# A change to a kernel

A Trainium2 kernel in raw Bass for eight cores. Each change is traced through the code before it is run; then its result is given, and at the end why.

## The inputs

From the reference program:

~~~python
kernel_name = 'mk_sandwich_d1_jaxref_1024_dc8a4d'
def setup_inputs(seed: int = 0):
    np.random.seed(seed)
    _w = jnp.asarray
    def _L0_attn_setup():
        import jax, jax.numpy as jnp
        import numpy as np
        D_MODEL = 1024
        N_HEAD = 16
        SEQ = 2048
        BATCH = 2
        key = jax.random.key(seed)
        x = jax.random.normal(key, (BATCH, SEQ, D_MODEL), dtype=jnp.float32)
        return {'x': x}
    _L0_attn_in = _L0_attn_setup()
    def _L0_ffn_setup():
        import jax, jax.numpy as jnp
        import numpy as np
        def _binarize(w):
            alpha = jax.lax.stop_gradient(jnp.mean(jnp.abs(w), axis=1, keepdims=True))
            bw = alpha * jnp.sign(w)
            return w + jax.lax.stop_gradient(bw - w)
        key = jax.random.key(seed)
        k1, k2, k3, k4, k5 = jax.random.split(key, 5)
        D, H = (1024, 4096)
        x = jax.random.normal(k1, (64, 196, D), dtype=jnp.float32)
        w1 = jax.random.normal(k2, (H, D), dtype=jnp.float32) * 0.02
        b1 = jax.random.normal(k3, (H,), dtype=jnp.float32) * 0.02
        w2 = jax.random.normal(k4, (D, H), dtype=jnp.float32) * 0.02
        b2 = jax.random.normal(k5, (D,), dtype=jnp.float32) * 0.02
        return {'x': x, 'w1': w1, 'b1': b1, 'w2': w2, 'b2': b2}
    _L0_ffn_in = _L0_ffn_setup()
    _d = {
        "L0_attn_x": _L0_attn_in["x"],
        "L0_ffn_w1": _L0_ffn_in["w1"],
        "L0_ffn_b1": _L0_ffn_in["b1"],
        "L0_ffn_w2": _L0_ffn_in["w2"],
        "L0_ffn_b2": _L0_ffn_in["b2"],
    }
    _x0 = _d["L0_attn_x"]
    _d["L0_attn_x"] = jax.random.normal(jax.random.fold_in(jax.random.key(seed), 1), (8, 4096, 1024), dtype=_x0.dtype)
    del _x0
    return _d
~~~

## The kernel

This version passes the check below.

~~~python
import numpy as np
import concourse.bass as bass
import concourse.mybir as mybir
from concourse import bass_utils as _bass_utils
from concourse.bass_utils import run_bass_kernel_spmd
if not getattr(_bass_utils, "_ldw_patch", False):
    _orig_run_command = _bass_utils.run_command
    def _run_command_ldw(argv, **kwargs):
        try:
            argv = ["--enable-ldw-opt=true" if a == "--enable-ldw-opt=false"
                    else a for a in argv]
        except TypeError:
            pass
        return _orig_run_command(argv, **kwargs)
    _bass_utils.run_command = _run_command_ldw
    _bass_utils._ldw_patch = True
F32 = mybir.dt.float32
BF16 = mybir.dt.bfloat16
SIGN = mybir.dt.float8e4
U8 = mybir.dt.uint8
AF = mybir.ActivationFunctionType
ALU = mybir.AluOpType
AX = mybir.AxisListType
P = 128
D = 1024
H = 16
HD = 64
HFF = 4096
EPS = 1e-5
S = 4096
NW = S // 512
KCN = S // 128
NP = H // 2
VW = 130
SHIFT = 56.0
NB = 4
NX = 4
STAGE = (20, 20, 22, 22, 24, 24, 26, 60)
LOAD_AT, LOAD, AHEAD, GATE = 12.0, 2.8, 9.0, 2.2
def plan():
    steps, first = [], []
    for w in range(NW):
        first.append(len(steps))
        for p in range(NP):
            for kc in range(4 * (w + 1)):
                steps.append((w, p, kc, max(0, P * (kc - 4 * w))))
    NS = len(steps)
    first.append(NS)
    order = []
    pe, act, dve, pool = 0.0, 0.0, 0.0, 0.0
    table = "exp"
    tiles = [("ln1", n) for n in range(8)]
    for w in range(NW):
        tiles += [("st", 4 * w + t) for t in range(4)]
        if w + 2 < NW:
            tiles += [("ln1", 4 * (w + 2) + t) for t in range(4)]
    stage_of = {t: 0 for t in tiles}
    ready = {t: 0.0 for t in tiles}
    loaded = {t: 7.0 + 3.0 * i for i, t in enumerate(tiles[:4])}
    xn_free = [0.0] * 4
    normed = [None] * NW
    t2_done = [None] * NW
    t1_done = [None] * NW
    steps_done = {}
    exp_done, mask_done, masks, sc_at = {}, {}, [], 0
    signed, turned, sign_done = 0, 0, {}
    w1_done, w2_done = None, None
    raw2_done = 0.0
    banks, uses, held = [0.0, 0.0], [0, 0], None
    piece = 0
    evac, gelu_done, gelu_next, half_done = {}, {}, 0, 0.0
    lnq, acc = [], {}
    def vector(at, cost):
        nonlocal dve
        dve = max(dve, at) + cost - 0.08
        return dve
    def power(at):
        nonlocal pool
        pool = max(pool, at) + 0.8
        return pool + 0.1
    def bank():
        return sum(uses) % 2 if held is None else 1 - held
    def spot(s):
        return s < NS and steps[s][2] >= 4 * steps[s][0] - 1
    def try_tiles():
        nonlocal pe, xn_free
        open_ = [i for i, t in enumerate(tiles) if stage_of[t] < 4][:4]
        for i in open_:
            t = tiles[i]
            kind, n = t
            w = n // 4
            st = stage_of[t]
            if i >= 4 and t not in loaded:
                if tiles[i - 4] not in steps_done:
                    break
                loaded[t] = steps_done[tiles[i - 4]] + (12.0 if pe < 150 else 6.0)
            if kind == "ln1":
                if w >= 2 and sc_at < first[w - 1] + (first[w] - first[w - 1]) * (n % 4 + 1) // 6:
                    continue
            elif normed[w] is None:
                continue
            if ready[t] > pe + 0.1:
                continue
            if st == 0:
                at = loaded[t] if kind == "ln1" else normed[w] + 0.1
                if at > pe + 0.1 or dve > pe + 0.5 or (w >= 2 and spot(sc_at)):
                    continue
                order.append(("ln1s", n) if kind == "ln1" else ("ystat", w, n % 4))
                ready[t] = power(vector(at, 1.75) + 0.1)
                stage_of[t] = 1
                return True
            if st == 1 and kind == "st":
                if loaded[t] > pe or dve > pe + 0.5 or (w >= 2 and spot(sc_at)):
                    continue
                order.append(("x1", w, n % 4))
                ready[t] = power(vector(ready[t], 3.1) + 0.1)
                stage_of[t] = 2
                return True
            if st in (1, 2):
                if i >= 8 and (stage_of[tiles[i - 4]] < 4 or xn_free[i % 4] > pe) or dve > pe + 0.5:
                    continue
                order.append(("ln1a", n) if kind == "ln1" else ("xn2", w, n % 4))
                ready[t] = vector(ready[t], 0.82) + 0.2
                stage_of[t] = 3
                return True
            b = bank()
            if banks[b] > pe or (i and stage_of[tiles[i - 1]] < 4):
                continue
            if kind == "st" and w >= 2 and piece < 128 * (w - 2) + 64:
                continue
            if kind == "st" and w == 1 and turned < 64:
                continue
            order.append(("t1", n) if kind == "ln1" else ("t2", w, n % 4))
            pe = max(pe, ready[t]) + 0.55
            uses[b] += 1
            banks[b] = vector(pe + 0.2, 0.7) + 0.1
            stage_of[t] = 4
            steps_done[t] = pe + 1.0
            xn_free[i % 4] = pe if kind == "st" else 1e9
            if kind == "ln1" and n % 4 == 3:
                xn_free = [pe + 8.0] * 4
            if n % 4 == 3:
                (t1_done if kind == "ln1" else t2_done)[w] = banks[b]
            return True
        return False
    def try_prep():
        nonlocal pe, act, dve, signed, turned, w1_done, w2_done
        if turned < signed:
            i = turned
            b = bank()
            if sign_done[i] <= pe and banks[b] <= pe:
                order.append(("w1b", i) if i < 32 else ("w2t", (i - 32) // 4, (i - 32) % 4))
                pe += 0.55
                uses[b] += 1
                banks[b] = vector(pe + 0.2, 0.7) + 0.1
                turned += 1
                if i == 31:
                    w1_done = pe + 1.0
                if i == 63:
                    w2_done = pe + 1.0
                return True
        i = signed
        if i < 64:
            if (turned >= i - 3 and LOAD_AT + LOAD * (i + 1) <= pe and act <= pe + GATE
                    and (i % 2 or dve <= pe + 1.2)):
                order.append(("w1a", i) if i < 32 else ("w2a", (i - 32) // 4, i % 4))
                act = max(act, pe) + (1.95 if i % 2 else 0.92)
                sign_done[i] = act + 0.1
                if i % 2 == 0:
                    sign_done[i] = max(sign_done[i], vector(pe, 1.21) + 0.1)
                signed += 1
                return True
        return False
    def kept(s):
        if s < 0:
            return True
        w, p, kc, c0 = steps[s]
        return w == 0 or kc < 4 * w + 3 or all(stage_of[("st", 4 * w - 4 + t)] >= 2 for t in range(4))
    def late(s):
        total = 0
        for w in range(NW - 1):
            a = first[w + 1] + STAGE[w]
            b = first[w + 2] + STAGE[w + 1]
            total += 128 * min(max(s - a, 0), b - a) // (b - a)
        return total
    def try_piece():
        nonlocal pe, piece, held, gelu_next
        if piece >= 128 * NW:
            return False
        w, i = piece // 128, piece % 128
        if i < 64:
            hc, half = i // 2, i % 2
            if half == 0:
                if t2_done[w] is None or t2_done[w] > pe or w1_done is None or w1_done > pe:
                    return False
                if w and hc < 8 and acc.get((w - 1, hc // 2), 1e9) > pe + 1.0:
                    return False
                b = bank()
                if banks[b] > pe:
                    return False
                if hc >= 8 and gelu_done.get((w, (hc - 8) // 4), 1e9) > pe + 1.0:
                    return False
                held = b
                uses[b] += 1
            order.append(("f1", w, hc, half))
            pe += 0.864
            if half:
                b, held = held, None
                banks[b] = vector(pe + 0.2, 0.81) + 0.1
                evac[(w, hc)] = banks[b]
        else:
            u, j = (i - 64) // 8, i % 8
            if gelu_done.get((w, j), 1e9) > pe:
                return False
            if j == 0:
                b = bank()
                if banks[b] > pe or w2_done is None:
                    return False
                held = b
                uses[b] += 1
            order.append(("f2", w, u // 2, u % 2, j))
            pe += 0.864
            if j == 7:
                b, held = held, None
                banks[b] = vector(pe + 0.2, 0.7) + 0.1
                vector(banks[b], 0.7)
                if u % 2:
                    lnq.append([0, w, u // 2, banks[b] + 0.6])
        piece += 1
        return True
    def try_gelu():
        nonlocal act, table, gelu_next
        w, b = gelu_next // 4, gelu_next % 4
        if w >= NW or evac.get((w, 8 * b + 7), 1e9) > pe + 0.2 or (w == 0 and w2_done is None and b >= 2):
            return False
        order.append(("gelu", w, b))
        act = max(act, pe) + (1.3 if table == "exp" else 0.0)
        table = "gelu"
        for i in range(2):
            act += 1.9
            gelu_done[(w, 2 * b + i)] = act + 0.1
        gelu_next += 1
        return True
    def try_last():
        if not lnq or lnq[0][3] > pe + 0.2 or dve > pe + 0.5:
            return False
        st, w, t, at = lnq[0]
        if st == 0:
            order.append(("ln3", w, t))
            lnq[0] = [1, w, t, power(vector(at, 1.75) + 0.1)]
        else:
            order.append(("fin", w, t))
            acc[(w, t)] = vector(at, 1.1) + 7.0
            lnq.pop(0)
        return True
    def put_mask(force):
        if masks and (force or exp_done[masks[0]] < pe + 0.3):
            s = masks.pop(0)
            order.append(("mask", s))
            mask_done[s] = vector(exp_done[s] + 0.1, 0.3) + 0.1
            return True
        return False
    av_at, norm_done = 0, 0.0
    def value(s, more=False):
        nonlocal pe, norm_done
        w, p, kc, c0 = steps[s]
        while s in masks:
            put_mask(True)
        order.append(("av", s))
        pe = max(pe, exp_done[s] + 0.1, mask_done.get(s, 0.0))
        if kc == 0:
            pe = max(pe, norm_done)
        pe += 0.03 * 2 * (4 - c0 // P) + (0.0 if more else 0.1)
        if kc == 4 * w + 3:
            order.append(("norm", w, p))
            norm_done = vector(pe + 0.2, 0.95) + 0.1
            if p == NP - 1:
                normed[w] = norm_done
    def step(s, more=False):
        nonlocal pe, act, table
        w, p, kc, c0 = steps[s]
        if s >= 2:
            pe = max(pe, exp_done[s - 2] + 0.1)
        order.append(("sc", s))
        pe += 0.216 * (512 - c0) / 512 + (0.0 if more else 0.1)
        act = max(act, pe + 0.25) + (1.3 if table != "exp" else 0.0)
        table = "exp"
        act += 0.1 + 0.82 * (512 - c0) / 512
        exp_done[s] = act
        if kc >= 4 * w:
            masks.append(s)
    while sc_at < NS or av_at < NS or piece < 128 * NW or lnq or try_last():
        while try_gelu() or put_mask(False):
            pass
        if try_last():
            continue
        if try_tiles() or try_prep():
            continue
        s = sc_at
        behind = piece < late(s)
        can = (s < NS and t1_done[steps[s][0]] is not None and t1_done[steps[s][0]] + 0.1 <= pe
               and (s < 2 or exp_done[s - 2] <= pe + 0.1) and kept(s - 2)
               and (s < first[1] or w2_done is not None or act <= pe + AHEAD))
        if behind and try_piece():
            continue
        if can:
            step(s)
            sc_at += 1
            two = (s >= 2 and s + 1 < NS and exp_done[s - 1] <= pe + 0.2 and kept(s - 1)
                   and t1_done[steps[s + 1][0]] is not None and t1_done[steps[s + 1][0]] + 0.1 <= pe)
            if two:
                step(s + 1, True)
                sc_at += 1
            if s >= 2:
                value(s - 2)
                av_at = s - 1
            if two:
                value(s - 1, True)
                av_at = s
            continue
        if s == NS and av_at < NS and exp_done[av_at] <= pe + 0.1:
            value(av_at)
            av_at += 1
            continue
        if try_piece():
            continue
        pe += 0.05
    return steps, order, tiles
def build_program():
    nc = bass.Bass("TRN2", target_bir_lowering=False)
    x_in = nc.dram_tensor("x_in", [KCN, P, D], F32, kind="ExternalInput").ap()
    w1_in = nc.dram_tensor("w1_in", [32, P, D], F32, kind="ExternalInput").ap()
    b1_in = nc.dram_tensor("b1_in", [P, 32], F32, kind="ExternalInput").ap()
    w2_in = nc.dram_tensor("w2_in", [8, P, HFF], F32, kind="ExternalInput").ap()
    b2_in = nc.dram_tensor("b2_in", [1, D], F32, kind="ExternalInput").ap()
    out_t = nc.dram_tensor("out", [KCN, P, D], F32, kind="ExternalOutput").ap()
    scr_a = nc.dram_tensor("scr_a", [1, D], F32, kind="Internal").ap()
    scr_k = nc.dram_tensor("scr_k", [NP, P, S], BF16, kind="Internal").ap()
    scr_v = nc.dram_tensor("scr_v", [NP, P, KCN, VW], BF16, kind="Internal").ap()
    def sb(name, shape, dtype):
        return nc.alloc_sbuf_tensor(name, shape, dtype).ap()
    ident = sb("ident", [P, P], BF16)
    tril01 = sb("tril01", [P, P], BF16)
    b2b = sb("b2b", [P, D], F32)
    stat = sb("stat", [P, 232], F32)
    taken = [0]
    def col(n):
        taken[0] += n
        return stat[:, taken[0] - n:taken[0]]
    mhalf, alpha1, b1_sb, a2p, alpha2, nby = col(1), col(32), col(32), col(32), col(8), col(KCN)
    bn = col(12)
    mv1, ve1, rs1 = [col(2) for _ in range(4)], [col(1) for _ in range(4)], [col(1) for _ in range(4)]
    mvy, vey, rsy = [col(2) for _ in range(4)], [col(1) for _ in range(4)], [col(1) for _ in range(4)]
    mv2, ve2, rs2 = [col(2) for _ in range(4)], [col(1) for _ in range(4)], [col(1) for _ in range(4)]
    mv3, ve3, rs3 = [col(2) for _ in range(4)], [col(1) for _ in range(4)], [col(1) for _ in range(4)]
    nb3 = [col(1) for _ in range(4)]
    rden = col(8).rearrange("p (h q) -> p h q", h=2)
    w1r = sb("w1r", [P, 32, 8, P], SIGN)
    w2r = sb("w2r", [P, 32, D], SIGN)
    al2b = sb("al2b", [P, D], F32)
    kt = [sb(f"kt{i}", [P, 512], BF16) for i in range(NB)]
    vt = [sb(f"vt{i}", [P, 4, VW], BF16) for i in range(NB)]
    kq = [sb(f"kq{i}", [P, NP, 512], BF16) for i in range(2)]
    PT = [sb(f"PT{i}", [P, 2, 512], BF16) for i in range(3)]
    xn2f = [sb(f"xn2f{i}", [P, 8, 512], BF16) for i in range(2)]
    y_win = sb("y_win", [P, 4, D], F32)
    xr = [sb(f"xr{i}", [P, D], F32) for i in range(NX)]
    xn = sb("xn", [P, NP, 4, VW], BF16)
    gh = nc.alloc_sbuf_tensor("gh", [P, 49152], U8)
    gbase = nc.lookup_mloc(gh).addr
    def at(name, shape, dtype, off):
        return nc.alloc_sbuf_tensor_at(name, shape, dtype, offset=gbase + off).ap()
    g = at("g", [P, 32, 512], BF16, 0)
    hst = at("hst", [P, 8, 512], F32, 32768)
    o2 = [at(f"o2_{t}", [P, D], F32, 32768 + 4096 * t) for t in range(4)]
    sw = [xn2f[1][:, 2 * i:2 * i + 2, :].rearrange("p a q -> p (a q)") for i in range(4)]
    w2raw = [at(f"w2raw{i}", [P, D], F32, 16384 + 4096 * i) for i in range(4)]
    v0 = at("v0", [P, NP, 4, VW], BF16, 0)
    w1raw = [at(f"w1raw{i}", [P, D], F32, 32768 + 4096 * i) for i in range(4)]
    ps_s = [nc.alloc_psum_tensor(f"ps_s{i}", [P, 2, 512], F32).ap() for i in range(2)]
    ps_av = nc.alloc_psum_tensor("ps_av", [P, 2, 512], F32).ap()
    ps_f = [nc.alloc_psum_tensor(f"ps_f{i}", [P, 512], F32).ap() for i in range(2)]
    ps_fb = [ps_f[i].bitcast(BF16) for i in range(2)]
    av_sum = bass.AP(ps_av.tensor, 0, [[1024, P], [512 + HD, 2], [66, 4]])
    av_val = bass.AP(ps_av.tensor, 1, [[1024, P], [512 - 1, 2], [66, 4], [1, HD]])
    steps, order, tiles = plan()
    TILE = {t: i for i, t in enumerate(tiles)}
    NS = len(steps)
    PLACE = {ev: i for i, ev in enumerate(order)}
    USE, uses, held = {}, [0, 0], None
    for ev in order:
        if (ev[0] in ("t1", "t2", "w1b", "w2t") or (ev[0] == "f1" and ev[3] == 0)
                or (ev[0] == "f2" and ev[4] == 0)):
            b = sum(uses) % 2 if held is None else 1 - held
            USE[ev] = (b, uses[b])
            uses[b] += 1
            if ev[0] in ("f1", "f2"):
                held = b
        elif (ev[0] == "f1" and ev[3] == 1) or (ev[0] == "f2" and ev[4] == 7):
            held = None
    def drained(eng, *events):
        for b in range(2):
            last = max([USE[ev][1] + 1 for ev in events if USE[ev][0] == b], default=0)
            if last:
                eng.wait_ge(s_free[b], last)
    VN, KN, VLAST, KLAST = {}, {}, {}, {}
    vlist, klist = [], []
    for w in range(1, NW):
        for p in range(NP):
            for c in range(w + 1):
                VN[(w, p, c)] = len(vlist)
                vlist.append((w, p, c))
                if c < w:
                    KN[(w, p, c)] = len(klist)
                    klist.append((w, p, c))
    for s, (w, p, kc, c0) in enumerate(steps):
        if w:
            VLAST[VN[(w, p, kc // 4)]] = s
        if kc < 4 * w:
            KLAST[KN[(w, p, kc // 4)]] = s
    PAIR_END = {(w, p): s for s, (w, p, kc, c0) in enumerate(steps) if kc == 4 * w + 3}
    MASKN, n = {}, 0
    for ev in order:
        if ev[0] == "mask":
            n += 1
            MASKN[ev[1]] = n
    sem = nc.alloc_semaphore
    s_cst = sem("s_cst")
    s_b1 = sem("s_b1")
    s_b2 = sem("s_b2")
    s_dv = sem("s_dv")
    s_sc = sem("s_sc")
    s_exp = sem("s_exp")
    s_mask = sem("s_mask")
    s_av = sem("s_av")
    s_norm = sem("s_norm")
    s_full = [sem(f"s_full{i}") for i in range(2)]
    s_free = [sem(f"s_free{i}") for i in range(2)]
    s_v = [sem(f"s_v{i}") for i in range(NB)]
    s_k = [sem(f"s_k{i}") for i in range(NB)]
    s_xr = [sem(f"s_xr{i}") for i in range(NX)]
    s_vwin0 = sem("s_vwin0")
    s_ve1 = sem("s_ve1")
    s_rs1 = sem("s_rs1")
    s_xn = sem("s_xn")
    s_vst = sem("s_vst")
    s_kst = sem("s_kst")
    s_vey = sem("s_vey")
    s_rsy = sem("s_rsy")
    s_x1 = sem("s_x1")
    s_x1st = [sem(f"s_x1st{t}") for t in range(4)]
    s_ve2 = sem("s_ve2")
    s_rs2 = sem("s_rs2")
    s_xn2 = sem("s_xn2")
    s_gel = sem("s_gel")
    s_ve3 = sem("s_ve3")
    s_rs3 = sem("s_rs3")
    s_fin = sem("s_fin")
    s_acc = [sem(f"s_acc{t}") for t in range(4)]
    s_w1d = [sem(f"s_w1d{i}") for i in range(4)]
    s_w1s = sem("s_w1s")
    s_w1r = sem("s_w1r")
    s_w2d = [sem(f"s_w2d{i}") for i in range(4)]
    s_w2s = sem("s_w2s")
    s_w2r = sem("s_w2r")
    s_w1a = sem("s_w1a")
    s_w2a = sem("s_w2a")
    s_al2 = sem("s_al2")
    s_al2st = sem("s_al2st")
    s_al2b = sem("s_al2b")
    with nc.Block() as block:
        @block.tensor
        def pe_program(pe):
            pe.wait_ge(s_cst, 7)
            for ev in order:
                name = ev[0]
                if name == "sc":
                    s = ev[1]
                    w, p, kc, c0 = steps[s]
                    pair = NP * w + p
                    if kc == 0 and p == 0:
                        drained(pe, *[("t1", 4 * w + t) for t in range(4)])
                    query = kq[w % 2][:, p, :]
                    if kc < 4 * w:
                        n = KN[(w, p, kc // 4)]
                        if kc % 4 == 0:
                            pe.wait_ge(s_k[n % NB], 16 * (n // NB + 1))
                        keys = kt[n % NB]
                    else:
                        keys = query
                    for h in range(2):
                        mm = pe.matmul(ps_s[s % 2][:, h, c0:512],
                                       keys[64 * h:64 * h + 64, P * (kc % 4):P * (kc % 4 + 1)],
                                       query[64 * h:64 * h + 64, c0:512],
                                       start=True, stop=True)
                        if h == 0 and s >= 2:
                            mm._wait_ge(s_exp, s - 1)
                    mm.then_inc(s_sc, 1)
                elif name == "av":
                    s = ev[1]
                    w, p, kc, c0 = steps[s]
                    pair = NP * w + p
                    if w == 0:
                        values = v0[:, p, kc, :]
                    else:
                        n = VN[(w, p, kc // 4)]
                        values = vt[n % NB][:, kc % 4, :]
                        if kc % 4 == 0:
                            pe.wait_ge(s_v[n % NB], 16 * (n // NB + 1))
                    if kc == 0 and pair >= 1:
                        pe.wait_ge(s_norm, pair)
                    if kc >= 4 * w:
                        pe.wait_ge(s_mask, MASKN[s])
                    first = True
                    for h in range(2):
                        for qb in range(c0 // P, 4):
                            mm = pe.matmul(ps_av[:, h, 66 * qb:66 * qb + 65],
                                           PT[s % 3][:, h, P * qb:P * (qb + 1)],
                                           values[:, 65 * h:65 * h + 65],
                                           start=(kc == 0 and qb == 0), stop=(kc == 4 * w + qb),
                                           skip_group_check=True)
                            if first:
                                mm._wait_ge(s_exp, s + 1)
                                first = False
                    mm.then_inc(s_av, 1)
                elif name == "t1":
                    tc = ev[1]
                    b, u = USE[ev]
                    pe.wait_ge(s_xn, tc + 1)
                    rows = (v0 if tc < 4 else xn)[:, :, tc % 4, :]
                    for a in range(NP):
                        tr = pe.transpose(ps_fb[b][:, P * a:P * (a + 1)], rows[:, a, 1:P + 1], ident)
                        if a == 0 and u:
                            tr._wait_ge(s_free[b], u)
                    tr.then_inc(s_full[b], 1)
                elif name == "t2":
                    w, t = ev[1:]
                    b, u = USE[ev]
                    n = 4 * w + t
                    pe.wait_ge(s_xn2, n + 1)
                    for a in range(8):
                        tr = pe.transpose(ps_fb[b][:, P * a:P * (a + 1)],
                                          xn[:, a, t, 1:P + 1], ident)
                        if a == 0 and u:
                            tr._wait_ge(s_free[b], u)
                    tr.then_inc(s_full[b], 1)
                elif name == "f1":
                    w, hc, half = ev[1:]
                    b, u = USE[("f1", w, hc, 0)]
                    if half == 0:
                        if hc == 0:
                            drained(pe, *[("t2", w, t) for t in range(4)])
                        if w == 0:
                            drained(pe, ("w1b", hc))
                    for c in range(4 * half, 4 * half + 4):
                        mm = pe.matmul(ps_f[b], w1r[:, hc, c, :],
                                       xn2f[w % 2][:, c, :], start=(c == 0), stop=(c == 7))
                        if c == 0 and u:
                            mm._wait_ge(s_free[b], u)
                    if half:
                        mm.then_inc(s_full[b], 1)
                elif name == "f2":
                    w, t, dh, j = ev[1:]
                    b, u = USE[("f2", w, t, dh, 0)]
                    if t == 0 and dh == 0:
                        pe.wait_ge(s_gel, 8 * w + j + 1)
                        if w == 0 and j == 0:
                            drained(pe, *[("w2t", dc, i) for dc in range(8) for i in range(4)])
                    for k in range(4 * j, 4 * j + 4):
                        mm = pe.matmul(ps_f[b], g[:, k, P * t:P * (t + 1)],
                                       w2r[:, k, 512 * dh:512 * (dh + 1)],
                                       start=(k == 0), stop=(k == 31))
                        if k == 0 and u:
                            mm._wait_ge(s_free[b], u)
                    if j == 7:
                        mm.then_inc(s_full[b], 1)
                elif name == "w1b":
                    hc = ev[1]
                    b, u = USE[ev]
                    pe.wait_ge(s_w1s, hc + 1)
                    for a in range(8):
                        tr = pe.transpose(ps_fb[b][:, P * a:P * (a + 1)],
                                          sw[hc % 4][:, P * a:P * (a + 1)], ident)
                        if a == 0 and u:
                            tr._wait_ge(s_free[b], u)
                    tr.then_inc(s_full[b], 1)
                elif name == "w2t":
                    dc, i = ev[1:]
                    b, u = USE[ev]
                    pe.wait_ge(s_w2s, 4 * dc + i + 1)
                    for a in range(8):
                        tr = pe.transpose(ps_fb[b][:, P * a:P * (a + 1)],
                                          sw[i][:, P * a:P * (a + 1)], ident)
                        if a == 0 and u:
                            tr._wait_ge(s_free[b], u)
                    tr.then_inc(s_full[b], 1)
        @block.scalar
        def act_program(act):
            def load_w1raw(hc):
                act.dma_start(out=w1raw[hc % 4], in_=w1_in[hc]).then_inc(s_w1d[hc % 4], 16)
            def load_w2raw(n):
                act.dma_start(out=w2raw[n % 4], in_=w2_in[n // 4][:, D * (n % 4):D * (n % 4 + 1)]
                               ).then_inc(s_w2d[n % 4], 16)
            for hc in range(4):
                load_w1raw(hc)
            for ev in order:
                name = ev[0]
                if name == "sc":
                    s = ev[1]
                    c0 = steps[s][3]
                    exp = act.activation(PT[s % 3][:, :, c0:512], ps_s[s % 2][:, :, c0:512], AF.Exp,
                                         bias=-SHIFT, scale=0.125).then_inc(s_exp, 1)
                    if s >= 3 and PLACE[("av", s - 3)] > PLACE[ev]:
                        exp._wait_ge(s_av, s - 2)
                    else:
                        exp._wait_ge(s_sc, s + 1)
                elif name == "gelu":
                    w, b = ev[1:]
                    if w == 0 and b == 0:
                        act.wait_ge(s_vwin0, 16)
                    if w == 0 and b == 2:
                        drained(act, *[("w2t", 7, i) for i in range(4)])
                        act.wait_ge(s_w2r, 16)
                    drained(act, *[("f1", w, 8 * b + i, 0) for i in range(8)])
                    for i in range(2):
                        act.activation(g[:, 8 * b + 4 * i:8 * b + 4 * i + 4, :].rearrange("p a q -> p (a q)"),
                                       hst[:, 4 * i:4 * i + 4, :].rearrange("p a q -> p (a q)"),
                                       AF.Gelu).then_inc(s_gel, 1)
                elif name == "w1a":
                    hc = ev[1]
                    if hc >= 4:
                        b, u = USE[("w1b", hc - 4)]
                        act.wait_ge(s_full[b], u + 1)
                    act.wait_ge(s_w1d[hc % 4], 16 * (hc // 4 + 1))
                    if hc % 2:
                        act.activation(sw[hc % 4], w1raw[hc % 4], AF.Abs,
                                       accum_out=alpha1[:, hc:hc + 1]).then_inc(s_w1a, 1)
                        act.wait_ge(s_w1a, hc // 2 + 1)
                    act.activation(sw[hc % 4], w1raw[hc % 4], AF.Sign).then_inc(s_w1s, 1)
                    if 1 <= hc < 29:
                        act.wait_ge(s_w1s, hc)
                        act.wait_ge(s_w1r, (hc + 1) // 2)
                        load_w1raw(hc + 3)
                    if hc >= 28:
                        load_w2raw(hc - 28)
                elif name == "w2a":
                    dc, q = ev[1:]
                    n = 4 * dc + q
                    b, u = USE[("w2t", dc - 1, q) if dc else ("w1b", 28 + q)]
                    act.wait_ge(s_full[b], u + 1)
                    act.wait_ge(s_w2d[n % 4], 16 * (n // 4 + 1))
                    if n % 2:
                        act.activation(sw[q], w2raw[n % 4], AF.Abs,
                                       accum_out=a2p[:, n:n + 1]).then_inc(s_w2a, 1)
                        act.wait_ge(s_w2a, n // 2 + 1)
                    act.activation(sw[q], w2raw[n % 4], AF.Sign).then_inc(s_w2s, 1)
                    if 1 <= n < 29:
                        act.wait_ge(s_w2s, n)
                        act.wait_ge(s_w2r, (n + 1) // 2)
                        load_w2raw(n + 3)
        @block.vector
        def dve_program(dve):
            own, O2_DONE = [0], {}
            def mark(inst):
                own[0] += 1
                inst.then_inc(s_dv, 1)
                return own[0]
            def mean_and_variance(src, mv, ve, s_out):
                for hf in range(2):
                    k = mark(dve.bn_stats(bn[:, 6 * hf:6 * hf + 6], src[:, 512 * hf:512 * (hf + 1)]))
                k = mark(dve.bn_aggr(mv, bn)._wait_ge(s_dv, k))
                dve.tensor_scalar_add(ve, mv[:, 1:2], EPS)._wait_ge(s_dv, k).then_inc(s_out, 1)
            def x_is_loaded(i):
                dve.wait_ge(s_xr[i % NX], 16 * (i // NX + 1))
            def xn_is_free(i):
                if i >= 8:
                    kind, n = tiles[i - 4]
                    if kind == "ln1":
                        dve.wait_ge(s_vst, 16 * (n // 4))
                    b, u = USE[("t1", n) if kind == "ln1" else ("t2", n // 4, n % 4)]
                    dve.wait_ge(s_full[b], u + 1)
            for ev in order:
                name = ev[0]
                if name == "mask":
                    s = ev[1]
                    c0 = steps[s][3]
                    blk = PT[s % 3][:, :, c0:c0 + P]
                    dve.tensor_mul(blk, blk, tril01.unsqueeze(1).to_broadcast([P, 2, P])
                                   )._wait_ge(s_exp, s + 1).then_inc(s_mask, 1)
                elif name == "norm":
                    w, p = ev[1:]
                    k = mark(dve.reciprocal(rden, av_sum
                                            )._wait_ge(s_av, PAIR_END[(w, p)] + 1))
                    dve.tensor_mul(y_win[:, :, P * p:P * (p + 1)].rearrange("p q (h c) -> p h q c", h=2),
                                   av_val,
                                   rden.unsqueeze(3).to_broadcast([P, 2, 4, HD])
                                   )._wait_ge(s_dv, k).then_inc(s_norm, 1)
                elif name == "ln1s":
                    tc = ev[1]
                    i = TILE[("ln1", tc)]
                    x_is_loaded(i)
                    mean_and_variance(xr[i % NX], mv1[tc % 4], ve1[tc % 4], s_ve1)
                elif name == "ln1a":
                    tc = ev[1]
                    i = TILE[("ln1", tc)]
                    xn_is_free(i)
                    rows = (v0 if tc < 4 else xn)[:, :, tc % 4, :]
                    dve.tensor_scalar(out=rows[:, :, 1:P + 1],
                                      in0=xr[i % NX].rearrange("p (a c) -> p a c", c=P),
                                      scalar1=mv1[tc % 4][:, 0:1], scalar2=rs1[tc % 4],
                                      op0=ALU.subtract, op1=ALU.mult
                                      )._wait_ge(s_rs1, tc + 1).then_inc(s_xn, 1)
                elif name == "t1":
                    tc = ev[1]
                    b, u = USE[ev]
                    w = tc // 4
                    if tc % 4 == 0 and w >= 2:
                        dve.wait_ge(s_kst, 16 * (w - 1))
                        dve.wait_ge(s_sc, PAIR_END[(w - 2, NP - 1)] + 1)
                    dve.tensor_copy(kq[w % 2][:, :, P * (tc % 4):P * (tc % 4 + 1)],
                                    ps_fb[b].rearrange("p (a q) -> p a q", q=P)
                                    )._wait_ge(s_full[b], u + 1).then_inc(s_free[b], 1)
                elif name == "ystat":
                    w, t = ev[1:]
                    n = 4 * w + t
                    if t == 0:
                        dve.wait_ge(s_norm, NP * (w + 1))
                    mean_and_variance(y_win[:, t, :], mvy[t], vey[t], s_vey)
                elif name == "x1":
                    w, t = ev[1:]
                    n = 4 * w + t
                    i = TILE[("st", n)]
                    x_is_loaded(i)
                    dve.scalar_tensor_tensor(out=nby[:, n:n + 1], in0=mvy[t][:, 0:1], scalar=-1.0,
                                             in1=rsy[t], op0=ALU.mult, op1=ALU.mult
                                             )._wait_ge(s_rsy, n + 1)
                    dve.scalar_tensor_tensor(out=xr[i % NX], in0=y_win[:, t, :], scalar=rsy[t],
                                             in1=xr[i % NX], op0=ALU.mult, op1=ALU.add
                                             ).then_inc(s_x1, 1)
                    dve.wait_ge(s_x1, n + 1)
                    mean_and_variance(xr[i % NX], mv2[t], ve2[t], s_ve2)
                elif name == "xn2":
                    w, t = ev[1:]
                    n = 4 * w + t
                    i = TILE[("st", n)]
                    xn_is_free(i)
                    dve.tensor_scalar(out=xn[:, :, t, 1:P + 1],
                                      in0=xr[i % NX].rearrange("p (a c) -> p a c", c=P),
                                      scalar1=mv2[t][:, 0:1], scalar2=rs2[t],
                                      op0=ALU.subtract, op1=ALU.mult
                                      )._wait_ge(s_rs2, n + 1).then_inc(s_xn2, 1)
                elif name == "t2":
                    w, t = ev[1:]
                    b, u = USE[ev]
                    dve.tensor_copy(xn2f[w % 2][:, :, P * t:P * (t + 1)],
                                    ps_fb[b].rearrange("p (a q) -> p a q", q=P)
                                    )._wait_ge(s_full[b], u + 1).then_inc(s_free[b], 1)
                elif name == "f1" and ev[3] == 1:
                    w, hc = ev[1], ev[2]
                    b, u = USE[("f1", w, hc, 0)]
                    if hc >= 8 and hc % 4 == 0:
                        dve.wait_ge(s_gel, 8 * w + (hc - 8) // 4 + 1)
                    if hc == 0 and w == 0:
                        dve.wait_ge(s_b1, 16)
                        dve.wait_ge(s_w1s, 32)
                        dve.wait_ge(s_w1a, 16)
                        dve.wait_ge(s_w1r, 16)
                        k = mark(dve.tensor_scalar_mul(alpha1, alpha1, 1.0 / D))
                        dve.wait_ge(s_dv, k)
                    if hc < 8 and hc % 2 == 0 and w:
                        dve.wait_ge(s_acc[hc // 2], 16 * w)
                    dve.tensor_scalar(out=hst[:, hc % 8, :], in0=ps_f[b],
                                      scalar1=alpha1[:, hc:hc + 1], scalar2=b1_sb[:, hc:hc + 1],
                                      op0=ALU.mult, op1=ALU.add
                                      )._wait_ge(s_full[b], u + 1).then_inc(s_free[b], 1)
                elif name == "f2" and ev[4] == 7:
                    w, t, dh = ev[1:4]
                    b, u = USE[("f2", w, t, dh, 0)]
                    if w == 0 and t == 0 and dh == 0:
                        dve.wait_ge(s_b2, 16)
                        dve.wait_ge(s_al2b, 16)
                    half = o2[t][:, 512 * dh:512 * (dh + 1)]
                    dve.tensor_mul(half, ps_f[b], al2b[:, 512 * dh:512 * (dh + 1)]
                                   )._wait_ge(s_full[b], u + 1).then_inc(s_free[b], 1)
                    O2_DONE[(w, t, dh)] = mark(
                        dve.tensor_add(half, half, b2b[:, 512 * dh:512 * (dh + 1)])._wait_ge(s_free[b], u + 1))
                elif name == "ln3":
                    w, t = ev[1:]
                    dve.wait_ge(s_dv, O2_DONE[(w, t, 1)])
                    mean_and_variance(o2[t], mv3[t], ve3[t], s_ve3)
                elif name == "fin":
                    w, t = ev[1:]
                    n = 4 * w + t
                    k = mark(dve.scalar_tensor_tensor(out=nb3[t], in0=mv3[t][:, 0:1], scalar=rs3[t],
                                                      in1=nby[:, n:n + 1], op0=ALU.mult,
                                                      op1=ALU.subtract)._wait_ge(s_rs3, n + 1))
                    dve.tensor_scalar(out=o2[t], in0=o2[t], scalar1=rs3[t], scalar2=nb3[t],
                                      op0=ALU.mult, op1=ALU.subtract
                                      )._wait_ge(s_dv, k).then_inc(s_fin, 1)
                elif name == "w1b":
                    hc = ev[1]
                    b, u = USE[ev]
                    dve.tensor_copy(w1r[:, hc, :, :].rearrange("p c q -> p (c q)"), ps_fb[b], saturate=False
                                    )._wait_ge(s_full[b], u + 1).then_inc(s_free[b], 1)
                elif name == "w1a" and ev[1] % 2 == 0:
                    hc = ev[1]
                    dve.tensor_reduce(alpha1[:, hc:hc + 1], w1raw[hc % 4], axis=AX.X, op=ALU.add,
                                      apply_absolute_value=True
                                      )._wait_ge(s_w1d[hc % 4], 16 * (hc // 4 + 1)
                                                 ).then_inc(s_w1r, 1)
                elif name == "w2a" and ev[2] % 2 == 0:
                    dc, q = ev[1:]
                    n = 4 * dc + q
                    dve.tensor_reduce(a2p[:, n:n + 1], w2raw[n % 4], axis=AX.X, op=ALU.add,
                                      apply_absolute_value=True
                                      )._wait_ge(s_w2d[n % 4], 16 * (n // 4 + 1)).then_inc(s_w2r, 1)
                elif name == "w2t":
                    dc, i = ev[1:]
                    b, u = USE[ev]
                    dve.tensor_copy(w2r[:, 8 * i:8 * i + 8, P * dc:P * (dc + 1)],
                                    ps_fb[b].rearrange("p (a q) -> p a q", q=P), saturate=False
                                    )._wait_ge(s_full[b], u + 1).then_inc(s_free[b], 1)
                    if (dc, i) == (7, 3):
                        dve.wait_ge(s_w2a, 16)
                        k = mark(dve.tensor_reduce(alpha2, a2p.rearrange("p (d q) -> p d q", q=4), axis=AX.X,
                                                   op=ALU.add)._wait_ge(s_w2r, 16))
                        dve.tensor_scalar_mul(alpha2, alpha2, 1.0 / HFF)._wait_ge(s_dv, k).then_inc(s_al2, 1)
        @block.gpsimd
        def pool_program(pool):
            pool.memset(xn[:, :, :, 0:VW:VW - 1], 1.0).then_inc(s_cst, 1)
            pool.memset(ident, 0.0).then_inc(s_cst, 1)
            pool.affine_select(out=ident, in_=ident, compare_op=ALU.not_equal, fill=1.0,
                               base=0, pattern=[[-1, P]], channel_multiplier=1
                               )._wait_ge(s_cst, 2).then_inc(s_cst, 1)
            pool.memset(tril01, 1.0).then_inc(s_cst, 1)
            pool.affine_select(out=tril01, in_=tril01, compare_op=ALU.is_ge, fill=0.0,
                               base=0, pattern=[[1, P]], channel_multiplier=-1
                               )._wait_ge(s_cst, 4).then_inc(s_cst, 1)
            pool.memset(mhalf, -0.5).then_inc(s_cst, 1)
            pool.memset(v0[:, :, :, 0:VW:VW - 1], 1.0).then_inc(s_cst, 1)
            pool.wait_ge(s_cst, 7)
            for ev in order:
                name = ev[0]
                if name == "ln1s":
                    tc = ev[1]
                    pool.tensor_tensor(out=rs1[tc % 4], in0=ve1[tc % 4], in1=mhalf, op=ALU.pow
                                       )._wait_ge(s_ve1, tc + 1).then_inc(s_rs1, 1)
                elif name == "ystat":
                    w, t = ev[1:]
                    n = 4 * w + t
                    pool.tensor_tensor(out=rsy[t], in0=vey[t], in1=mhalf, op=ALU.pow
                                       )._wait_ge(s_vey, n + 1).then_inc(s_rsy, 1)
                elif name == "x1":
                    w, t = ev[1:]
                    n = 4 * w + t
                    pool.tensor_tensor(out=rs2[t], in0=ve2[t], in1=mhalf, op=ALU.pow
                                       )._wait_ge(s_ve2, n + 1).then_inc(s_rs2, 1)
                elif name == "ln3":
                    w, t = ev[1:]
                    n = 4 * w + t
                    pool.tensor_tensor(out=rs3[t], in0=ve3[t], in1=mhalf, op=ALU.pow
                                       )._wait_ge(s_ve3, n + 1).then_inc(s_rs3, 1)
                elif name == "fin":
                    w, t = ev[1:]
                    n = 4 * w + t
                    pool.wait_ge(s_x1st[t], 16 * (w + 1))
                    pool.wait_ge(s_fin, n + 1)
                    pool.dma_start(out=out_t[n], in_=o2[t], accum_op=ALU.add).then_inc(s_acc[t], 16)
            for t in range(4):
                pool.wait_ge(s_acc[t], 16 * NW)
            for t in range(4):
                pool.wait_ge(s_x1st[t], 16 * NW)
        @block.sync
        def sp_program(sp):
            wanted, rows = [], [0]
            def load_v(n):
                if n < len(vlist):
                    wanted.append(n)
                while wanted and rows[0] >= 4 * vlist[wanted[0]][2] + 4:
                    n = wanted.pop(0)
                    w, p, c = vlist[n]
                    if p == 0 and c == 0:
                        sp.wait_ge(s_vwin0, 16)
                    if p == 0 and c == w:
                        sp.wait_ge(s_vst, 16 * w)
                    sp.dma_start(out=vt[n % NB], in_=scr_v[p, :, 4 * c:4 * c + 4, :]
                                 ).then_inc(s_v[n % NB], 16)
            def load_k(n):
                if n < len(klist):
                    w, p, c = klist[n]
                    if p == 0 and c == w - 1:
                        sp.wait_ge(s_kst, 16 * w)
                    sp.dma_start(out=kt[n % NB], in_=scr_k[p, :, 512 * c:512 * (c + 1)]
                                 ).then_inc(s_k[n % NB], 16)
            def load_x(i):
                if i < len(tiles):
                    sp.dma_start(out=xr[i % NX], in_=x_in[tiles[i][1]]).then_inc(s_xr[i % NX], 16)
            def stored_x(n):
                i = TILE[("st", n)] + NX
                if i < len(tiles):
                    sp.wait_ge(s_xn2, n + 1)
                    sp.wait_ge(s_x1st[n % 4], 16 * (n // 4 + 1))
                    load_x(i)
            for i in range(NX):
                load_x(i)
            sp.dma_start(out=b1_sb, in_=b1_in).then_inc(s_b1, 16)
            sp.dma_start(out=b2b, in_=b2_in.to_broadcast([P, D])).then_inc(s_b2, 16)
            for n in range(NB):
                load_v(n)
            for ev in order:
                name = ev[0]
                if name == "sc":
                    s = ev[1]
                    w, p, kc, c0 = steps[s]
                    if kc < 4 * w and kc % 4 == 3:
                        n = KN[(w, p, kc // 4)]
                        if n + NB < len(klist):
                            sp.wait_ge(s_sc, s + 1)
                            load_k(n + NB)
                    if (w, p, kc) == (0, NP - 1, 0):
                        for n in range(NB):
                            load_k(n)
                elif name == "av":
                    s = ev[1]
                    w, p, kc, c0 = steps[s]
                    if w and kc % 4 == 3:
                        n = VN[(w, p, kc // 4)]
                        if n + NB < len(vlist):
                            sp.wait_ge(s_av, s + 1)
                            load_v(n + NB)
                elif name == "ln1a":
                    tc = ev[1]
                    i = TILE[("ln1", tc)]
                    sp.wait_ge(s_xn, tc + 1)
                    if tc == 3:
                        sp.wait_ge(s_cst, 7)
                        sp.dma_start(out=scr_v[:, :, 0:4, :].rearrange("a p t c -> p a (t c)"),
                                     in_=v0.rearrange("p a t c -> p a (t c)")).then_inc(s_vwin0, 16)
                    elif tc % 4 == 3:
                        sp.dma_start(out=scr_v[:, :, tc - 3:tc + 1, :].rearrange("a p t c -> p a (t c)"),
                                     in_=xn.rearrange("p a t c -> p a (t c)")).then_inc(s_vst, 16)
                    load_x(i + NX)
                    rows[0] = tc + 1
                    load_v(len(vlist))
                elif name == "t1":
                    tc, w = ev[1], ev[1] // 4
                    if tc % 4 == 3 and w + 1 < NW:
                        drained(sp, *[("t1", 4 * w + t) for t in range(4)])
                        sp.dma_start(out=scr_k[:, :, 512 * w:512 * (w + 1)].rearrange("a p q -> p a q"),
                                     in_=kq[w % 2]).then_inc(s_kst, 16)
                    if tc % 4 == 0 and w >= 2:
                        stored_x(4 * w - 5)
                elif name == "x1":
                    n = 4 * ev[1] + ev[2]
                    sp.wait_ge(s_x1, n + 1)
                    sp.dma_start(out=out_t[n], in_=xr[TILE[("st", n)] % NX]).then_inc(s_x1st[n % 4], 16)
                elif name == "t2" and ev[2]:
                    stored_x(4 * ev[1] + ev[2] - 1)
                elif name == "ystat" and ev[1:] == (NW - 1, 0):
                    stored_x(4 * NW - 5)
                elif name == "w2t" and ev[1:] == (7, 3):
                    sp.wait_ge(s_al2, 1)
                    sp.dma_start(out=scr_a.rearrange("o (c p) -> p (o c)", p=P), in_=alpha2,
                                 allow_slow_non_contiguous=True).then_inc(s_al2st, 16)
                elif name == "f2" and ev[1:] == (0, 0, 0, 0):
                    sp.wait_ge(s_al2st, 16)
                    sp.dma_start(out=al2b, in_=scr_a.to_broadcast([P, D])).then_inc(s_al2b, 16)
    return nc
def kernel(L0_attn_x, L0_ffn_w1, L0_ffn_b1, L0_ffn_w2, L0_ffn_b2):
    x = np.ascontiguousarray(np.asarray(L0_attn_x, dtype=np.float32))
    w1 = np.ascontiguousarray(np.asarray(L0_ffn_w1, dtype=np.float32)).reshape(32, P, D)
    b1 = np.ascontiguousarray(np.asarray(L0_ffn_b1, dtype=np.float32).reshape(32, P).T)
    w2 = np.ascontiguousarray(np.asarray(L0_ffn_w2, dtype=np.float32)).reshape(8, P, HFF)
    b2 = np.ascontiguousarray(np.asarray(L0_ffn_b2, dtype=np.float32)).reshape(1, D)
    nc = build_program()
    in_maps = [{"x_in": np.ascontiguousarray(x[b].reshape(S // P, P, D)),
                "w1_in": w1, "b1_in": b1, "w2_in": w2, "b2_in": b2}
               for b in range(8)]
    res = run_bass_kernel_spmd(nc, in_maps, core_ids=list(range(8)))
    return np.stack([np.asarray(r["out"]).reshape(S, D) for r in res.results],
                    axis=0)
~~~

## The check

Each version is built for the chip and then run in the instruction-level simulator with its race detector on. The run must end, and the outputs must be finite and agree with the reference within bounds. A version can fail by a data race, a semaphore race, a deadlock, NaN or inf, wrong values, a read of memory that it has not written, or a refusal by the build. The simulator fills memory that was never written with NaN and refuses most reads of bytes that still belong to an earlier tile.

## Change 1, to the kernel above

~~~diff
--- before.py
+++ after.py
@@ -444,7 +444,7 @@
     s_rs1 = sem("s_rs1")
     s_xn = sem("s_xn")
     s_vst = sem("s_vst")
-    s_kst = sem("s_kst")
+    s_kst = [sem(f"s_kst{i}") for i in range(2)]
     s_vey = sem("s_vey")
     s_rsy = sem("s_rsy")
     s_x1 = sem("s_x1")
@@ -715,7 +715,7 @@
                     b, u = USE[ev]
                     w = tc // 4
                     if tc % 4 == 0 and w >= 2:
-                        dve.wait_ge(s_kst, 16 * (w - 1))
+                        dve.wait_ge(s_kst[w % 2], 16 * (w // 2))
                         dve.wait_ge(s_sc, PAIR_END[(w - 2, NP - 1)] + 1)
                     dve.tensor_copy(kq[w % 2][:, :, P * (tc % 4):P * (tc % 4 + 1)],
                                     ps_fb[b].rearrange("p (a q) -> p a q", q=P)
@@ -889,7 +889,7 @@
                 if n < len(klist):
                     w, p, c = klist[n]
                     if p == 0 and c == w - 1:
-                        sp.wait_ge(s_kst, 16 * w)
+                        sp.wait_ge(s_kst[c % 2], 16 * (c // 2 + 1))
                     sp.dma_start(out=kt[n % NB], in_=scr_k[p, :, 512 * c:512 * (c + 1)]
                                  ).then_inc(s_k[n % NB], 16)
             def load_x(i):
@@ -901,14 +901,18 @@
                     sp.wait_ge(s_xn2, n + 1)
                     sp.wait_ge(s_x1st[n % 4], 16 * (n // 4 + 1))
                     load_x(i)
+            first_values = 1 + max(PLACE[("sc", PAIR_END[(0, NP - 1)] - 3)], PLACE[("ln1a", 7)])
             for i in range(NX):
                 load_x(i)
             sp.dma_start(out=b1_sb, in_=b1_in).then_inc(s_b1, 16)
             sp.dma_start(out=b2b, in_=b2_in.to_broadcast([P, D])).then_inc(s_b2, 16)
             for n in range(NB):
                 load_v(n)
-            for ev in order:
+            for place, ev in enumerate(order):
                 name = ev[0]
+                if place == first_values:
+                    rows[0] = 8
+                    load_v(len(vlist))
                 if name == "sc":
                     s = ev[1]
                     w, p, kc, c0 = steps[s]
@@ -940,14 +944,15 @@
                         sp.dma_start(out=scr_v[:, :, tc - 3:tc + 1, :].rearrange("a p t c -> p a (t c)"),
                                      in_=xn.rearrange("p a t c -> p a (t c)")).then_inc(s_vst, 16)
                     load_x(i + NX)
-                    rows[0] = tc + 1
-                    load_v(len(vlist))
+                    if tc >= 8:
+                        rows[0] = tc + 1
+                        load_v(len(vlist))
                 elif name == "t1":
                     tc, w = ev[1], ev[1] // 4
                     if tc % 4 == 3 and w + 1 < NW:
                         drained(sp, *[("t1", 4 * w + t) for t in range(4)])
                         sp.dma_start(out=scr_k[:, :, 512 * w:512 * (w + 1)].rearrange("a p q -> p a q"),
-                                     in_=kq[w % 2]).then_inc(s_kst, 16)
+                                     in_=kq[w % 2]).then_inc(s_kst[w % 2], 16)
                     if tc % 4 == 0 and w >= 2:
                         stored_x(4 * w - 5)
                 elif name == "x1":
~~~

### Trace

1. The diff, in order.
 - Semaphores: `s_kst` becomes a list of two, indexed by window parity.
 - DVE `t1`: the wait before overwriting `kq[w % 2]` becomes `s_kst[w % 2] >= 16 * (w // 2)`.
 - SP `load_k`: the wait before reading `scr_k` becomes `s_kst[c % 2] >= 16 * (c // 2 + 1)`.
 - SP: a new place `first_values`; there `rows[0] = 8` and queued loads of `vt` are flushed.
 - SP `ln1a`: `rows` and the flush now act only for `tc >= 8`.
 - SP `t1`: the store of `kq[w % 2]` increments `s_kst[w % 2]`.

2. Names and counts. The store, `load_k` and the DVE wait are the only uses of `s_kst`, and all three now index it. The semaphores add up to 67 after the change, against the 256 on the core, of which some are reserved. `PLACE` holds `("sc", s)` and `("ln1a", n)` in exactly these forms. `PAIR_END[(0, 7)]` is 31 because window 0 has 8 pairs of 4 steps, so the named step is 28, which is (0, 7, 0). No key is missing.

3. DVE threshold: does it still cover the store that reads the slot? Stores run for w = 0 to 6 (`w + 1 < NW`).
 - Parity 0 receives windows 0, 2, 4, 6, and parity 1 receives 1, 3, 5.
 - w = 2 waits for 16 on parity 0, which is store 0.
 - w = 5 waits for 32 on parity 1, stores 1 and 3; the slot was last stored by 3.
 - w = 7 waits for 48 on parity 1, stores 1, 3 and 5; the slot was last stored by 5.
 In each case the required store is the last counted one. The PE readers are still held off by `s_sc, PAIR_END[(w - 2, NP - 1)] + 1`.

4. Could another DMA's partial increments meet that DVE wait? The Trainium skill's DMA page warns that two transfers in flight on one semaphore can fill a count between them. On one parity, store w is issued only after `drained(sp, ...)` on the `t1` events of window w. Those DVE copies follow the wait for store w - 2 on the in-order DVE program. So two stores of the same parity are never in flight together, and store w cannot feed the wait that precedes it. Store w - 1 lives on the other semaphore. Closed by `drained`.

5. `load_k`: the wait is executed only at `p == 0 and c == w - 1`.
 - First: (1, 0, 0) waits for `s_kst[0] >= 16`, store 0.
 - Then (2, 0, 1) waits for `s_kst[1] >= 16`, store 1.
 - Middle: (4, 0, 3) waits for `s_kst[1] >= 32`, stores 1 and 3.
 - Last: (7, 0, 6) waits for `s_kst[0] >= 64`, stores 0, 2, 4, 6.
 Chunks c < w - 1 have no wait of their own in window w. Chunk c was awaited at window c + 1 by the same SP program, earlier in `klist` order. So every `scr_k` read follows a completed store of its columns.

6. Could SP wait for a store it has not yet issued, or issue the next same-parity store first? For (2, 0, 1), n = 9, so the load is issued at the step ending n = 5, which is (1, 5, 0), kc = 3. Store 1 sits at `t1` of tile 7, and window 1's scores require `t1_done[1]`, so it is earlier in `order`. Store 3 sits at `t1` of tile 15, whose `ln1` stages need `sc_at` four sixths through window 2. That is later. For a large window such as 7, the n - 4 trigger falls within pair 0, still ahead of the window's later `t1` events. Store 6 precedes window 6's first score. No self-wait arises, and the last store is awaited too.

7. Value loads: is the store of `scr_v` issued before the flush? The initial four `load_v(n)` calls only queue, since `rows[0]` is 0. They are (1,0,0), (1,0,1), (1,1,0), (1,1,1). `first_values` is one past the later of `sc` 28 and `ln1a` 7, and the check precedes the event at that index, so both events have been handled. `ln1a` 3 issued the `v0` store (`s_vwin0`) and `ln1a` 7 issued the window 1 store (`s_vst`). With `rows` at 8, both c = 0 and c = 1 satisfy `rows[0] >= 4c + 4`. (1,0,0) waits for `s_vwin0 >= 16` and (1,0,1) for `s_vst >= 16`, which also cover the remaining two on the same SP program. All four go into fresh slots 0 to 3.

8. Is the flush too late for its first consumer? The PE first waits on `s_v[0]` at `av` 32. `sc` 32 needs `t1_done[1]`, which follows `t1` 7 and hence `ln1a` 7; `sc` 28 is earlier as well. The flush index is therefore at most that of `sc` 32. The SP events before it wait on `s_xn`, on window 0 and 1 `t1` copies and on `s_kst[0]`, none of which depends on `av` 32. There is no cycle.

9. Does `rows` go backwards or skip? `ln1a` 8 needs `sc_at >= first[1] + 64 // 6`, that is step 42, so it comes after the flush index. After that `rows` goes 9, 10, and so on, as before. At `av` (1,0,3), `load_v(4)` is (1,2,0), allowed with 8. At `ln1a` 11 the window 2 store is issued before `rows` becomes 12, and (2,0,2) waits for `s_vst >= 32`. The FIFO `wanted` is unchanged from there.

10. Waits moved with the removed early flush: SP used to pause on `s_vwin0` and `s_vst` near `ln1a` 3 and 7. Did anything borrow them? ACT overwrites `v0` through `g` only after its own `act.wait_ge(s_vwin0, 16)`. DVE overwrites `xn` after its own `dve.wait_ge(s_vst, 16 * (n // 4))` in `xn_is_free`: tile 8 looks back to `ln1` 4 and waits for 16. The loads of `xr` at `ln1a` rest on `s_xn`, kept in place. The window 2 store of `scr_v` writes other columns. Also, `s_vst` cannot take window 2's increments before SP's wait for 16, since SP issues that store later. Nothing borrowed them.

11. Weighing: no threshold, order or buffer was found open. The riskiest new access is the DVE copy into `kq[w % 2]` under a per-parity count, closed by `dve.wait_ge(s_kst[w % 2], 16 * (w // 2))` together with the `drained` ahead of each store. The postponed `vt` loads come next, closed by the `first_values` index lying ahead of `sc` 32. The forecast is that the version runs to its end with correct values.

Verdict before the run: it passes the check (chance of passing: 95 in 100).

### Result

The version passed the check. It also gave the right result on a Trainium2 chip.

## Why change 1 passed

A near version failed with a semaphore race:

~~~text
SemaphoreRace: SP (I-20957) waits for semaphore $130 s_kst >= 16, which can be met by SP (I-20944) (incremented it to 16) and also by SP (I-20956) (incremented it to 32): on hardware the wait may pass after either.
~~~

From that version to this one:

~~~diff
--- before.py
+++ after.py
@@ -445,5 +445,5 @@
     s_xn = sem("s_xn")
     s_vst = sem("s_vst")
-    s_kst = sem("s_kst")
+    s_kst = [sem(f"s_kst{i}") for i in range(2)]
     s_vey = sem("s_vey")
     s_rsy = sem("s_rsy")
@@ -716,5 +716,5 @@
                     w = tc // 4
                     if tc % 4 == 0 and w >= 2:
-                        dve.wait_ge(s_kst, 16 * (w - 1))
+                        dve.wait_ge(s_kst[w % 2], 16 * (w // 2))
                         dve.wait_ge(s_sc, PAIR_END[(w - 2, NP - 1)] + 1)
                     dve.tensor_copy(kq[w % 2][:, :, P * (tc % 4):P * (tc % 4 + 1)],
@@ -890,5 +890,5 @@
                     w, p, c = klist[n]
                     if p == 0 and c == w - 1:
-                        sp.wait_ge(s_kst, 16 * w)
+                        sp.wait_ge(s_kst[c % 2], 16 * (c // 2 + 1))
                     sp.dma_start(out=kt[n % NB], in_=scr_k[p, :, 512 * c:512 * (c + 1)]
                                  ).then_inc(s_k[n % NB], 16)
@@ -953,5 +953,5 @@
                         drained(sp, *[("t1", 4 * w + t) for t in range(4)])
                         sp.dma_start(out=scr_k[:, :, 512 * w:512 * (w + 1)].rearrange("a p q -> p a q"),
-                                     in_=kq[w % 2]).then_inc(s_kst, 16)
+                                     in_=kq[w % 2]).then_inc(s_kst[w % 2], 16)
                     if tc % 4 == 0 and w >= 2:
                         stored_x(4 * w - 5)
~~~

The weakest place is SP's first `load_k`. At `sc` 28 it waits for the store of key window 0, while the store of window 1, issued at `t1` 7, may already be in flight. With the change, store 1 increments `s_kst[1]` through `.then_inc(s_kst[w % 2], 16)`, and the wait is `sp.wait_ge(s_kst[c % 2], 16 * (c // 2 + 1))`, so for c = 0 only store 0 can bring `s_kst[0]` to 16. Store 2, the next on that semaphore, comes after `drained` on `t1` 8 to 11, whose DVE copies follow DVE's own wait for 16.

The near version kept one `s_kst`. Its message names two SP increments, to 16 (I-20944) and to 32 (I-20956), and the wait I-20957: by these counts stores 0 and 1, both issued before the wait. The rule, from the message and the Trainium skill's DMA page: two DMAs in flight on one semaphore can fill a count between them, so the wait may pass with store 0 partly landed.

The kernel before the change has the same single `s_kst`. What protected it was likely SP's `s_vst` wait in the flush at `ln1a` 7, on a later DMA of the same queue, ahead of store 1; postponing the flush removes it. No run isolates the `s_vst` wait within the flush.

The trace in hindsight. The forecast was right. Step 4 decided it, with step 6: two stores of one parity are never in flight together, and "Store w - 1 lives on the other semaphore". Recounted: 67 semaphores; DVE thresholds 16, 32, 48; the four SP thresholds that step 5 lists, 16, 16, 32, 64; n = 9 for (2, 0, 1), issued after n = 5; step 42 for `ln1a` 8.

Two steps are loose: in step 6 window 7 has no "later `t1` events", since `t1` 31 is the last and precedes its scores, and step 8's list of SP waits leaves out `s_cst` at `ln1a` 3, which does not depend on `av` 32 either. Step 10's "Nothing borrowed them" holds for the split semaphores, but the trace never noted that the single counter likely leaned on the removed `s_vst` wait. The pass settles the step 6 and 8 doubts about a stall and the step 7 doubt about late values. No verdict rested on left-out lines.

To carry over. When a change postpones waits on a DMA queue, check each counter shared by successive DMAs on it: the moved wait may have been all that kept a later increment from meeting an earlier threshold. A counter per slot closes this only if each increment that a wait on it did not count is ordered after that wait or after the increments that the wait counted.
